# A change to a kernel

A Trainium2 kernel in raw Bass. Each change is traced through the code before it is run; then its result is given, and at the end why.

## The inputs

From the reference program:

~~~python
kernel_name = 'mk_adj_resnorm_d1_adj_r2_369131'
_drawn_inputs = setup_inputs
def setup_inputs(seed: int=0):
    np.random.seed(seed)
    _w = jnp.asarray
    def _rec_inputs():
        import jax
        import jax.numpy as jnp
        _gk = jax.random.key(seed)
        x = -9.806e-05 + 1 * jax.random.normal(jax.random.fold_in(_gk, 1), (8192, 128), jnp.float32)
        _a = jax.random.bernoulli(jax.random.fold_in(_gk, 2), 0.00195312, (8192, 8192))
        _a = jnp.logical_or(_a, jnp.swapaxes(_a, -1, -2))
        _a = jnp.logical_or(_a, jnp.eye(8192, dtype=bool))
        _af = _a.astype(jnp.float32)
        _af = _af * jax.random.uniform(jax.random.fold_in(_gk, 3), (8192, 8192), jnp.float32, 0.05, 1)
        adj = _af
        return (x, adj)
    x, adj = _rec_inputs()
    def _L0_gnn_setup():
        import jax, jax.numpy as jnp
        import numpy as np
        def _lap_mul(A, x):
            d = 1.0 / jnp.sqrt(jnp.sum(A, axis=-1))
            return d[:, None] * (A @ (d[:, None] * x))
        key = jax.random.key(seed)
        k1, k2, k3, k4, k5, k6 = jax.random.split(key, 6)
        N, D_IN, D_OUT = (2048, 128, 128)
        x = jax.random.normal(k1, (N, D_IN), dtype=jnp.float32)
        A = jax.random.uniform(k2, (N, N), dtype=jnp.float32)
        s1 = 1.0 / np.sqrt(D_IN)
        W1 = jax.random.uniform(k3, (D_IN, D_OUT), minval=-s1, maxval=s1, dtype=jnp.float32)
        b1 = jax.random.uniform(k4, (D_OUT,), minval=-s1, maxval=s1, dtype=jnp.float32)
        W2 = jax.random.uniform(k5, (D_IN, D_OUT), minval=-s1, maxval=s1, dtype=jnp.float32)
        b2 = jax.random.uniform(k6, (D_OUT,), minval=-s1, maxval=s1, dtype=jnp.float32)
        return {'x': x, 'A': A, 'W1': W1, 'b1': b1, 'W2': W2, 'b2': b2, 'sigma': 1, 'k': 4}
    _L0_gnn_all = _L0_gnn_setup()
    _L0_gnn_in = {k: v for k, v in _L0_gnn_all.items() if k in ('W1', 'b1', 'W2', 'b2')}
    del _L0_gnn_all
    return {'x': x, 'adj': adj, 'L0_gnn_W1': _L0_gnn_in['W1'], 'L0_gnn_b1': _L0_gnn_in['b1'], 'L0_gnn_W2': _L0_gnn_in['W2'], 'L0_gnn_b2': _L0_gnn_in['b2']}
def setup_inputs(seed=0):
    import zlib
    import numpy as np
    out = dict(_drawn_inputs(seed))
    spreads = {}
    factors = {}
    for name, (base, spread) in spreads.items():
        noise = np.random.default_rng([zlib.crc32(name.encode()), seed]).standard_normal(out[name].shape)
        drawn = base * np.exp(spread * noise) if base else spread * noise
        out[name] = jnp.asarray(drawn.astype(out[name].dtype))
    for name, factor in factors.items():
        out[name] = (out[name] * factor).astype(out[name].dtype)
    return out
~~~

## The kernel

This version passes the check below. Parts that the changes do not touch are left out, as marked.

~~~python
from contextlib import ExitStack
import concourse.bass as bass
from concourse import mybir
P = 128
N = 8192
D = 128
NB = N // P
SB = 1024
NS = N // SB
BS = SB // P
HP = P // 2
HSB = SB // 2
CH = 512
HB = BS // 2
RING = 3
TOPK = 4
EPS_D2 = 1e-10
EPS_LN = 1e-5
ALU = mybir.AluOpType
ACT = mybir.ActivationFunctionType
AX = mybir.AxisListType
F32 = mybir.dt.float32
# ... lines 23 to 25 left out
TILES_A = NS * NS
TILES_B = NS * (NS - 1) // 2
QB = NS * (NS + 1) // 2
QC = QB + TILES_B
def gnn_kernel(nc, at, xt, x, w12, b1, b2, out, q_dram, xw2_dram, z_dram):
    with ExitStack() as ctx:
        def sb(name, shape, dt=F32):
            return ctx.enter_context(nc.sbuf_tensor(name, shape, dt))
        def sem(name):
            return ctx.enter_context(nc.semaphore(name))
        ring_at = -(-nc.sbuf_base // 32) * 32
        ring = sb("ring", [P, RING, BS, SB])
        Y = sb("Y", [P, NB, D])
        U_at = -(-nc.sbuf_base // 32) * 32
        U = sb("U", [P, N])
# ... lines 41 to 86 left out
        S = part[:, 0, NB * TOPK:2 * NB * TOPK].rearrange("p (b k) -> p b k", k=TOPK)
        topi = part[:, 0, 2 * NB * TOPK:3 * NB * TOPK].bitcast(U32).rearrange("p (b k) -> p b k", k=TOPK)
# ... lines 89 to 92 left out
        G = gath.rearrange("p (q k d) -> p q k d", q=2, k=TOPK)
        ps = ctx.enter_context(nc.psum_tensor("ps", [P, 8, CH], F32))
        PROD, BC, SMALL = 0, 4, 6
# ... lines 96 to 146 left out
        z_staged = sem("z_staged")
        scores_done = sem("scores_done")
        max_done = sem("max_done")
        row_free = sem("row_free")
# ... lines 151 to 165 left out
        Z_OPS, SPLIT_OPS, F_OPS, LN_OPS = 8, 5, 5, 11
        SHARE = 1
        PARTS = 2 * NS - 1
        def products_before(n):
            if n >= TILES_A:
                return QB + n - TILES_A
            i, r = divmod(n, NS)
            return i * (i + 1) // 2 + max(0, r - (NS - 1 - i))
        def over(column, n):
            return column.rearrange("p (b a) -> p b a", a=1).to_broadcast([P, BS, n])
        def plain(engine):
            engine.sem_inc(passed, 1)
# ... lines 178 to 181 left out
        def _(sp):
            for dst, src in ((w12s[:, :], w12), (b1s[:, :], b1), (b2r, b2)):
                sp.dma_start(dst, src).then_inc(consts_in, 16)
            for q in range(2):
                cols = slice(q * N // 2, (q + 1) * N // 2)
                sp.dma_start(xt_all[:, cols], xt[:, cols]).then_inc(xt_in[q], 16)
            def pass_on(slot, h, turn):
                sp.wait_ge(half_sem[2 * slot + h], turn * 16 + 16)
                sp.sem_inc(half_loaded, 1)
            def load(slot, h, tile):
                sp.dma_start(ring[:, slot, h * HB:(h + 1) * HB, :],
                             at[tile, :, h * HB:(h + 1) * HB, :]).then_inc(half_sem[2 * slot + h], 16)
            tiles = [(i, r) for i in range(NS) for r in range(NS)]
            for n, (i, r) in enumerate(tiles):
                for h in range(2):
                    if n:
                        pass_on((n - 1) % RING, h, (n - 1) // RING)
                    if n >= RING:
                        sp.wait_ge(part_done, min(2 * (n - RING) + h + 1, 2 * TILES_A))
                        if products_before(n - RING + 1):
                            sp.wait_ge(w_used[h], products_before(n - RING + 1))
                    load(n % RING, h, i * NS + r)
            for h in range(2):
                pass_on((TILES_A - 1) % RING, h, (TILES_A - 1) // RING)
            def pass_quarter(k, turn):
                sp.wait_ge(quarter_sem[k], turn * 16 + 16)
                sp.sem_inc(quarter_loaded, 1)
            def load_tile(u, tile, fresh=False):
                for k in range(4):
                    if not (fresh and k < 2):
                        pass_quarter((k - 2) % 4, u + (-1 if k < 2 else 0))
                    if isinstance(u, int) and u == 0:
                        sp.wait_ge(part_done, 2 * TILES_A - 4)
                        sp.wait_ge(w_used[1], products_before(TILES_A - 2))
                    else:
                        sp.wait_ge(hi_ready, u * 4 + (k - 3))
                        sp.wait_ge(lo_ready, u * 4 + (k - 3))
                        if k == 3:
                            sp.wait_ge(lo_shared, u)
                    sp.dma_start(raw[:, 2 * k:2 * k + 2, :], at[tile, :, 2 * k:2 * k + 2, :]).then_inc(quarter_sem[k], 16)
            load_tile(0, (NS - 2) * NS, True)
            for m in range(2, NS):
                u0 = m * (m - 1) // 2
                with sp.Fori(0, m) as r:
                    load_tile(r + u0, r + (NS - 1 - m) * NS)
            for k in (2, 3):
                pass_quarter(k, TILES_B - 1)
            for h in range(2):
                sp.wait_ge(staged[h], QC)
                sp.wait_ge(y_lo_ready[h], TILES_B)
                sp.wait_ge(xw2_stored[h], NB // HB // 2 * 16)
            sp.dma_start(Y.rearrange("p (s b) d -> p s (b d)", b=HB),
                         xw2_dram.rearrange("s p c -> p s c")).then_inc(xw2_loaded, 16)
            load_tile(TILES_B, 0, True)
            sp.wait_ge(z_stored, 16 * NS)
            sp.wait_ge(z_step, Z_OPS * NS)
            z_nodes = z_dram.rearrange("(b p) (t d) -> b (p t) d", p=HP, t=2)
            def load_zi(b, q):
                sp.dma_start(zi[:, q, :], z_nodes[bass.ds(b, 1), :, :].rearrange("a p d -> (a p) d")
                             ).then_inc(zi_sem[q], 16)
            for q in range(2):
                load_zi(q, q)
            with sp.Fori(1, NB // 2) as g:
                for q in range(2):
                    sp.wait_ge(diff_done, g * 2 + (q - 1))
                    load_zi(g * 2 + q, q)
            with sp.Fori(1, NS * NS) as c:
                load_tile(c + TILES_B, c)
            for k in (2, 3):
                pass_quarter(k, TILES_B + NS * NS - 1)
        @block.tensor
        def _(pe):
            def open_sums(row):
                if not (isinstance(row, int) and row < 2):
                    pe.wait_ge(sum_kept, row - 1)
                for c in range(2):
                    pe.matmul(ps[:, (row % 2) * 2 + c, :], zeros[:, 0:P], zeros[:, :], start=True, stop=False,
                              skip_group_check=True)
            def product(q, n, row, close=False):
                for c in range(2):
                    for b in range(BS):
                        if c == 0 and b % HB == 0:
                            pe.wait_ge(half_loaded, n * 2 + (1 + b // HB))
                            pe.wait_ge(staged[b // HB], q + 1)
                        mm = pe.matmul(ps[:, (row % 2) * 2 + c, :], ystage[:, b // HB, b % HB, :],
                                       ring[:, n % RING, b, c * CH:(c + 1) * CH],
                                       start=False, stop=(b == BS - 1), skip_group_check=True)
                        if c == 1 and b % HB == HB - 1:
                            mm.then_inc(w_used[b // HB], 1)
            def product_of_parts(q, row):
                u = q - QB if isinstance(q, int) else q + (-QB)
                for k in range(4):
                    h = k // 2
                    pe.wait_ge(hi_ready, u * 4 + (k + 1))
# ... lines 276 to 281 left out
                    for c in range(2):
                        for b in (2 * k, 2 * k + 1):
                            for y, a in ((0, a_hi), (0, a_lo), (1, a_hi)):
                                mm = pe.matmul(ps[:, (row % 2) * 2 + c, :], y_parts[:, h, y, b % HB, :],
                                               a[:, b, c * CH:(c + 1) * CH],
                                               start=False, stop=(k == 3 and b == BS - 1 and y == 1),
                                               skip_group_check=True)
                    mm.then_inc(parts_used, 1)
            def close_sums(q, of_parts=True):
                if not of_parts:
                    pe.wait_ge(w_used[1], q + 1)
                else:
                    pe.wait_ge(parts_used, (q + (1 - QB)) * 4)
                pe.sem_inc(sum_done, 1)
            def spread_d(f):
                pe.wait_ge(diag_ready, f + 1)
                if f:
                    pe.wait_ge(split_step, SPLIT_OPS * f)
                for c in range(2):
                    mm = pe.matmul(ps[:, BC + c, :], ones[:, :],
                                   diag[:, c * HB:(c + 1) * HB, :].rearrange("p b i -> p (b i)"),
                                   start=True, stop=True)
                mm.then_inc(bc_done, 1)
            def squares(f):
                pe.wait_ge(zsq_ready, f + 1)
                for c in range(2):
                    mm = pe.matmul(ps[:, BC + c, :], ones[:, :], zsq[:, c * CH:(c + 1) * CH], start=True, stop=True)
                mm.then_inc(sq_done, 1)
                if f:
                    pe.wait_ge(zt_kept, f)
                for b in range(BS):
                    mm = pe.transpose(ps[:, SMALL + b // HB, (b % HB) * P:(b % HB + 1) * P],
                                      U[:, ((NS - 1 - f) * BS + b) * P:((NS - 1 - f) * BS + b + 1) * P], ident[:, :])
                mm.then_inc(zt_done, 1)
            pe.wait_ge(const_step, 5)
            pe.wait_ge(consts_in, 48)
            pe.matmul(ps[:, SMALL, 0:D], ones[0:1, :], b2r, start=True, stop=True).then_inc(b2_done, 1)
            with pe.Fori(0, NB // HB // 2) as g:
                for q in range(2):
                    pe.wait_ge(xts_ready, g * 2 + (q + 1))
                    pe.wait_ge(proj_kept, g * 4 + 2 * q)
                    for b in range(HB):
                        mm = pe.matmul(ps[:, 2 * q + b // 2, (b % 2) * 2 * D:(b % 2 + 1) * 2 * D],
                                       xts[:, q, b * P:(b + 1) * P], w12s[:, :], start=True, stop=True)
                    mm.then_inc(proj_done, 1)
            pe.wait_ge(proj_kept, 2 * NB // HB)
            pe.wait_ge(b2_kept, 1)
            for i in range(NS):
                q0 = i * (i + 1) // 2
                open_sums(i)
                if i:
                    with pe.Fori(0, i) as k:
                        product(k + q0, k + (NS * i + NS - 1 - i), i)
                pe.wait_ge(row_step, PARTS * (i + 1))
# ... lines 336 to 363 left out
            with pe.Fori(0, NB // 2) as g:
                for q in range(2):
                    pe.wait_ge(z_staged, g * 4 + (2 * q + 2))
                    for cc in range(NS):
                        pair = 2 * (cc % 4)
                        pe.wait_ge(z_lo_ready, cc + 1)
                        pe.wait_ge(folded, g * (2 * NS) + (NS * q + cc + 1))
                        for c in range(2):
# ... lines 372 to 375 left out
                            mm = pe.matmul(ps[:, pair + c, :], negsel[:, :], sqp[:, cols], start=False, stop=True)
                        mm.then_inc(scores_done, 1)
            def turn(i):
                pe.wait_ge(sum_kept, i + (2 * NS))
                pe.wait_ge(ln_step, i * LN_OPS)
                for b in range(BS):
                    mm = pe.transpose(ps[:, BC + b // HB, (b % HB) * P:(b % HB + 1) * P],
                                      acc[:, b * P:(b + 1) * P], ident[:, :])
                mm.then_inc(turned, 1)
            pe.wait_ge(folded, 4 + NS * NB)
            def row_c(i, later):
                row = i + (2 * NS - 1)
                open_sums(row)
                product_of_parts(i * NS + QC, row)
                if later:
                    turn(i - 1)
                with pe.Fori(1, NS) as r:
                    product_of_parts(i * NS + r + QC, row)
                close_sums(i * NS + (QC + NS - 1))
# ... lines 395 to 399 left out
        def _(act):
            def stage(q, j):
                for h in range(2):
                    if not (isinstance(q, int) and q == 0):
                        act.wait_ge(w_used[h], q)
                    act.activation(ystage[:, h, :, :], Y[:, bass.ds(j * BS + h * HB, HB), :],
                                   ACT.Copy).then_inc(staged[h], 1)
            def stage_scaled(q, j):
                act.wait_ge(d_ready, j + 1)
                for h in range(2):
                    if q:
                        act.wait_ge(w_used[h], q)
                    for b in range(HB):
                        blk = j * BS + h * HB + b
                        ins = act.activation(ystage[:, h, b, :], Y[:, blk, :], ACT.Copy, scale=dn[:, blk:blk + 1])
                    ins.then_inc(staged[h], 1)
                act.wait_ge(staged[1], q + 1)
                act.sem_inc(diag_staged, 1)
            def first_of_weights(q, j, h):
                act.activation(y_parts[:, h, 0, :, :], Y[:, bass.ds(j * BS + h * HB, HB), :],
                               ACT.Copy).then_inc(staged[h], 1)
            def first_of_tile(u, k):
                act.wait_ge(quarter_loaded, u * 4 + (k + 1))
                if not (isinstance(u, int) and u == 0):
                    act.wait_ge(parts_used, u * 4 + (k - 3))
                act.activation(a_hi[:, 2 * k:2 * k + 2, :], raw[:, 2 * k:2 * k + 2, :],
                               ACT.Copy).then_inc(hi_ready, 1)
            def first_parts(q, j, between=None):
                u = q - QB if isinstance(q, int) else q + (-QB)
                for h in range(2):
                    if isinstance(u, int) and u == 0:
                        act.wait_ge(w_used[h], q)
                    else:
                        act.wait_ge(parts_used, u * 4 + (2 * h - 2))
                    first_of_weights(q, j, h)
                    for k in (2 * h, 2 * h + 1):
                        first_of_tile(u, k)
                    if h == 0 and between:
                        between()
            act.wait_ge(b2_done, 1)
            act.activation(b2b[:, 0, :], ps[:, SMALL, 0:D], ACT.Copy).then_inc(b2_kept, 1)
            def feed_xt(s, q):
                act.activation(xts[:, q, :], xt_all[:, bass.ds(s * CH, CH)], ACT.Copy).then_inc(xts_ready, 1)
            for q in range(2):
                act.wait_ge(xt_in[q], 16)
            for q in range(2):
                feed_xt(q, q)
            with act.Fori(0, NB // HB // 2) as g:
                for q in range(2):
                    both = ps[:, 2 * q:2 * q + 2, :].rearrange("p c (b w d) -> p (c b) w d", w=2, d=D)
# ... lines 450 to 460 left out
            for i in range(NS):
                q0 = i * (i + 1) // 2
                if i > 1:
                    with act.Fori(1, i) as k:
                        stage(k + q0, k)
                act.wait_ge(rnat_done, i + 1)
# ... lines 467 to 474 left out
            def square(f):
                act.wait_ge(z_step, Z_OPS * (f + 1))
                if f:
                    act.wait_ge(sq_done, f)
                act.activation(zsq, U[:, (NS - 1 - f) * SB:(NS - f) * SB],
                               ACT.Square).then_inc(zsq_ready, 1)
            def store_z(f):
                act.wait_ge(zt_done, f + 1)
                if f:
                    act.wait_ge(z_stored, 16 * f)
                act.activation(z_rows.rearrange("p b d -> p (b d)"),
                               ps[:, SMALL:SMALL + 2, :].rearrange("p c i -> p (c i)"), ACT.Copy).then_inc(zt_kept, 1)
                act.wait_ge(zt_kept, f + 1)
                act.dma_start(z_dram[(NS - 1 - f) * HSB:(NS - f) * HSB, :].rearrange(
                    "(b p) (t d) -> (p t) b d", p=HP, t=2), z_rows).then_inc(z_stored, 16)
            for m in range(1, NS):
                q0 = QB + m * (m - 1) // 2
                for k in range(min(m, 3)):
                    first_parts(q0 + k, NS - m + k, (lambda: square(m - 1)) if k == 2 else None)
                if m < 3:
                    square(m - 1)
                if m > 3:
                    with act.Fori(3, m) as k:
                        first_parts(k + q0, k + (NS - m))
                store_z(m - 1)
            square(NS - 1)
            store_z(NS - 1)
            act.wait_ge(sum_kept, 2 * NS - 1)
            act.wait_ge(parts_used, 4 * TILES_B)
            for j in range(NS):
                act.activation(z_hi[:, j * SB:(j + 1) * SB], U[:, j * SB:(j + 1) * SB], ACT.Copy
                               ).then_inc(z_hi_ready, 1)
            def keep_odd(b, cc):
                act.wait_ge(scores_done, b * NS + (cc + 1))
                act.wait_ge(folded, b * NS + (cc + 1))
                act.activation(odd[:, cc % 4, :], ps[:, 2 * (cc % 4):2 * (cc % 4) + 2, :].rearrange(
                    "p c (n t) -> p (c n) t", t=2)[:, :, 1], ACT.Copy).then_inc(odd_ready, 1)
            def square_diff(b, q):
                act.wait_ge(diff_done, b + 1)
                for c in range(2 * TOPK):
                    ins = act.activation(zg[q][:, c, :], zg[q][:, c, :], ACT.Square, accum_out=cand[q][:, c:c + 1])
                ins.then_inc(diff_squared, 1)
            for b in range(2):
                for cc in range(NS):
                    keep_odd(b, cc)
            with act.Fori(1, NB // 2) as g:
                for q in range(2):
                    for cc in range(NS):
                        keep_odd(g * 2 + q, cc)
                        if cc == 5:
                            square_diff(g * 2 + (q - 2), q)
            for q in range(2):
                square_diff(NB - 2 + q, q)
            for k in range(4):
                first_of_tile(TILES_B, k)
            act.wait_ge(dist_step, 1)
            act.activation(S, topv, ACT.Sqrt).then_inc(root_done, 1)
            act.wait_ge(root_done, 1)
            act.activation(S, S, ACT.Exp, scale=-0.5).then_inc(s_ready, 1)
            act.wait_ge(deg_step, 2)
            act.activation(d2n[:, :], d2n[:, :], ACT.Sqrt).then_inc(root_done, 1)
            def keep_sums(i):
                act.wait_ge(sum_done, i + (2 * NS))
                act.wait_ge(turned, i)
                act.activation(acc.rearrange("p (c i) -> p c i", c=2),
                               ps[:, bass.ds(((i + 1) % 2) * 2, 2), :], ACT.Copy).then_inc(sum_kept, 1)
            act.wait_ge(q_ready, 1)
            for h in range(2):
                act.wait_ge(parts_used, 4 * TILES_B)
                first_of_weights(QC, 1, h)
            with act.Fori(1, NS) as r:
                act.wait_ge(q_ready, r + 1)
                first_parts(r + QC, (r + 1) % NS)
            with act.Fori(1, NS) as i:
                first_parts(i * NS + QC, (i + 1) % NS)
                keep_sums(i - 1)
                with act.Fori(1, NS) as r:
                    first_parts(i * NS + r + QC, (i + 1 + r) % NS)
            keep_sums(NS - 1)
        @block.vector
        def _(dve):
            def sum_half(n, h):
                dve.wait_ge(half_loaded, n * 2 + (h + 1))
                dve.tensor_reduce(part[:, h, :],
                                  ring[:, n % RING, h * HB:(h + 1) * HB, :].rearrange("p b i -> p i b"),
                                  AX.X, ALU.add).then_inc(part_done, 1)
            with dve.Fori(0, NS) as i:
                dve.wait_ge(row_step, i * PARTS)
                sum_half(i * NS, 0)
                dve.wait_ge(rnat_done, i)
                sum_half(i * NS, 1)
                with dve.Fori(0, NS - 1) as r:
                    for h in range(2):
                        dve.wait_ge(row_step, i * PARTS + r * 2 + (h + 1))
                        sum_half(i * NS + r + 1, h)
            dve.wait_ge(rnat_done, NS)
            dve.wait_ge(b2_done, 1)
            def second_part(u, k):
                blocks = slice(2 * k, min(2 * k + 2, BS - SHARE))
                dve.wait_ge(hi_ready, u * 4 + (k + 1))
                dve.tensor_tensor(a_lo[:, blocks, :], raw[:, blocks, :], a_hi[:, blocks, :].bitcast(F32),
                                  ALU.subtract).then_inc(lo_ready, 1)
            def second_parts(u):
                for k in range(4):
                    second_part(u, k)
            def finish(f, c, fresh):
                sup = (f * (NS - 1) + (NS - 1)) % NS
                def z_op(k, instruction):
                    instruction.then_inc(z_step, 1)
                    dve.wait_ge(z_step, f * Z_OPS + (k + 1))
# ... lines 585 to 589 left out
                else:
                    dve.wait_ge(sum_done, f + NS)
                    z_op(4 * c, dve.tensor_tensor(ztmp[:, :], u, ps[:, ((f + 1) % 2) * 2 + c, :], ALU.add))
                    if c == 1:
                        dve.sem_inc(sum_kept, 1)
                z_op(4 * c + 1, dve.tensor_tensor(ztmp[:, :], ztmp[:, :], ps[:, BC + c, :], ALU.mult))
                z_op(4 * c + 2, dve.tensor_scalar(ztmp[:, :], ztmp[:, :], b1s[:, :], None, ALU.add))
                z_op(4 * c + 3, dve.scalar_tensor_tensor(out=u, in0=ztmp[:, :], scalar=0.1, in1=ztmp[:, :],
                                                         op0=ALU.mult, op1=ALU.max))
            def split(f):
                sup = (f * (NS - 1) + (NS - 1)) % NS
# ... lines 601 to 634 left out
            dve.wait_ge(sq_done, NS)
            dve.wait_ge(parts_used, 4 * TILES_B)
            dve.wait_ge(z_stored, 16 * NS)
            dve.sem_inc(row_free, 2)
            dve.wait_ge(split_step, SPLIT_OPS * NS)
            dve.wait_ge(zt_kept, NS)
            dve.sem_inc(folded, 4)
            def fold(b, q, chunks):
                for cc in chunks:
                    dve.wait_ge(odd_ready, b * NS + (cc + 1))
                    if cc == 0:
                        dve.wait_ge(row_free, b + 1)
                    even = ps[:, 2 * (cc % 4):2 * (cc % 4) + 2, :].rearrange("p c (n t) -> p (c n) t", t=2)[:, :, 0]
                    dve.tensor_tensor(rows[q][:, cc * CH:(cc + 1) * CH], even, odd[:, cc % 4, :], ALU.max
                                      ).then_inc(folded, 1)
            def best(b, q):
                dve.wait_ge(folded, b * NS + (NS + 4))
                plain(dve)
                dve.max(top8[:, q, :], rows[q]).then_inc(max_done, 1)
            def find(b, q):
                dve.wait_ge(max_done, b + 1)
                plain(dve)
                dve.max_index(idx8[:, q, :], top8[:, q, :], rows[q]).then_inc(row_free, 1)
            def keep_pairs(b, q):
                dve.wait_ge(row_free, b + 3)
                plain(dve)
                dve.tensor_copy(pairs[:, bass.ds(b, 1), :], idx8[:, q:q + 1, 0:TOPK]).then_inc(pair_ready, 1)
                dve.tensor_copy(gidx[:, q, :], idx8[:, q, 0:TOPK]).then_inc(pair_ready, 1)
            def negate(b, q):
                dve.wait_ge(diff_squared, b + 1)
                dve.tensor_scalar(ncand[:, :], cand[q], -1.0, None, ALU.mult).then_inc(f_step, 1)
            def order(b):
                dve.wait_ge(f_step, b * F_OPS + 1)
                plain(dve)
                dve.max(best8, ncand[:, :]).then_inc(f_step, 1)
            def place(b):
                dve.wait_ge(f_step, b * F_OPS + 2)
                plain(dve)
                dve.max_index(slot8, best8, ncand[:, :]).then_inc(f_step, 1)
            def keep_nearest(b):
                dve.wait_ge(f_step, b * F_OPS + 3)
                plain(dve)
                dve.tensor_copy(topv[:, bass.ds(b, 1), :], stat[:, 2:3, 0:TOPK]).then_inc(f_step, 1)
                dve.tensor_copy(topi[:, bass.ds(b, 1), :], stat[:, 3:4, 0:TOPK].bitcast(U32)).then_inc(f_step, 1)
                dve.wait_ge(f_step, b * F_OPS + 5)
            def decide(b, q):
                negate(b, q)
                order(b)
                place(b)
                keep_nearest(b)
            fold(0, 0, range(NS))
            fold(1, 1, (0, 1))
            best(0, 0)
            fold(1, 1, (2, 3, 4))
            find(0, 0)
            keep_pairs(0, 0)
            fold(1, 1, (5, 6, 7))
            with dve.Fori(1, NB // 2) as g:
                for q in range(2):
                    b = g * 2 + q
                    fold(b, q, (0,))
                    best(b - 1, 1 - q)
                    fold(b, q, (1, 2, 3, 4))
                    find(b - 1, 1 - q)
                    fold(b, q, (5,))
                    negate(b - 2, q)
                    keep_pairs(b - 1, 1 - q)
                    order(b - 2)
                    fold(b, q, (6,))
                    place(b - 2)
                    fold(b, q, (7,))
                    keep_nearest(b - 2)
            best(NB - 1, 1)
            find(NB - 1, 1)
            keep_pairs(NB - 1, 1)
            decide(NB - 2, 0)
            decide(NB - 1, 1)
            dve.tensor_scalar(topv, topv, -1.0, EPS_D2, ALU.mult, ALU.add).then_inc(dist_step, 1)
            flat = diag.rearrange("p b i -> p (b i)")
            c_f, p_f, w_step, term = (flat[:, t * NB * TOPK:(t + 1) * NB * TOPK].rearrange("p (b k) -> p b k", k=TOPK)
                                      for t in range(4))
            node = ztmp[:, 0:NB * TOPK].rearrange("p (b k) -> p b k", k=TOPK)
            maps = [0]
            def mapped(instruction):
                instruction.then_inc(map_step, 1)
                maps[0] += 1
                dve.wait_ge(map_step, maps[0])
            dve.wait_ge(row_free, NB + 2)
            second_part(TILES_B, 0)
            mapped(dve.tensor_copy(c_f, topi))
            mapped(dve.tensor_copy(p_f, pairs))
            mapped(dve.tensor_tensor(w_step[:, :, 1:TOPK], p_f[:, :, 1:TOPK], p_f[:, :, 0:TOPK - 1], ALU.subtract))
            mapped(dve.tensor_scalar(w_step[:, :, 1:TOPK], w_step[:, :, 1:TOPK], 2.0, -2.0, ALU.mult, ALU.add))
            mapped(dve.tensor_scalar(term, p_f[:, :, 0:1].to_broadcast([P, NB, TOPK]), 2.0, None, ALU.mult))
            mapped(dve.tensor_tensor(node, term, c_f, ALU.add))
            for k in range(1, TOPK):
                mapped(dve.tensor_scalar(term, c_f, 2.0 * k, None, ALU.is_ge))
                mapped(dve.tensor_tensor(term, term, w_step[:, :, k:k + 1].to_broadcast([P, NB, TOPK]), ALU.mult))
                mapped(dve.tensor_tensor(node, node, term, ALU.add))
            mapped(dve.tensor_copy(topi, node))
            dve.wait_ge(s_ready, 1)
            dve.tensor_reduce(d2n[:, :], S, AX.X, ALU.add).then_inc(deg_step, 1)
            dve.wait_ge(deg_step, 1)
            dve.tensor_tensor(d2n[:, :], d2n[:, :], rn[:, :], ALU.add).then_inc(deg_step, 1)
            second_part(TILES_B, 1)
            dve.wait_ge(root_done, 2)
            dve.reciprocal(d2n[:, :], d2n[:, :]).then_inc(deg_step, 1)
            dve.wait_ge(deg_step, 3)
            dve.wait_ge(xw2_loaded, 16)
            for j in [*range(1, NS), 0]:
                if j in (2, 4):
                    second_part(TILES_B, 1 + j // 2)
                yj = Y[:, j * BS:(j + 1) * BS, :]
                dve.tensor_tensor(yj, yj, over(d2n[:, j * BS:(j + 1) * BS], D), ALU.mult).then_inc(q_ready, 1)
            dve.tensor_copy(gidx[:, 0, :], topi[:, 0, :]).then_inc(gidx_ready, 1)
            def weighted_sum(row, col, blk, t, n):
                dve.wait_ge(g_sem[t], n * (16 * TOPK))
                gs = gsum[:, row % 2, bass.ds(col, 1), :].rearrange("p a d -> p (a d)")
                for k in range(TOPK):
                    sk = S[:, bass.ds(blk, 1), k:k + 1].rearrange("p a k -> p (a k)")
                    if k == 0:
                        dve.tensor_scalar(gs, G[:, t, k, :], sk, None, ALU.mult).then_inc(g_step, 1)
                    else:
                        dve.wait_ge(g_step, blk * TOPK + k)
                        dve.scalar_tensor_tensor(out=gs, in0=G[:, t, k, :], scalar=sk, in1=gs,
                                                 op0=ALU.mult, op1=ALU.add).then_inc(g_step, 1)
            def pair(i, rr, first=False, between=()):
                for t in range(2):
                    blk = i * BS + rr * 2 + t
                    if not (first and t == 0):
                        second_parts(blk + TILES_B)
                    if t == 1:
                        weighted_sum(i, rr * 2, blk - 1, 0, i * HB + rr + 1)
                    elif isinstance(rr, int) and rr == 0:
                        if not first:
                            weighted_sum(i + 1, BS - 1, blk - 1, 1, i * HB)
                    else:
                        weighted_sum(i, rr * 2 - 1, blk - 1, 1, i * HB + rr)
                    if not (first and t == 0):
                        dve.wait_ge(g_step, blk * TOPK)
                    dve.tensor_copy(gidx[:, 1 - t:2 - t, :],
                                    topi[:, bass.ds((blk + 1) % NB, 1), :]).then_inc(gidx_ready, 1)
                    for step in between[t:t + 1]:
                        step(i - 1)
            def ln(i, steps):
                for n, step in steps:
                    if n:
                        dve.wait_ge(ln_step, i * LN_OPS + n)
                    step().then_inc(ln_step, 1)
            def residual(i):
                dve.wait_ge(turned, i + 1)
                ln(i, [(0, lambda: dve.tensor_tensor(obuf.rearrange("p b d -> p (b d)"),
                                                     ps[:, BC:BC + 2, :].rearrange("p c i -> p (c i)"),
                                                     gsum[:, i % 2, :, :].rearrange("p b d -> p (b d)"), ALU.add)),
                       (1, lambda: dve.tensor_tensor(obuf, obuf, over(d2n[:, bass.ds(i * BS, BS)], D), ALU.mult))])
            def add_x(i):
                dve.wait_ge(x_loaded, (i + 1) * 16)
                ln(i, [(2, lambda: dve.tensor_tensor(xin, xin, b2b[:, :, :].to_broadcast([P, BS, D]), ALU.add)),
                       (3, lambda: dve.tensor_tensor(obuf, obuf, xin, ALU.add))])
            def centre(i):
                ln(i, [(4, lambda: dve.tensor_reduce(stat[:, 0, :], obuf, AX.X, ALU.add)),
                       (5, lambda: dve.tensor_scalar(stat[:, 1, :], stat[:, 0, :], 1.0 / D, None, ALU.mult)),
                       (6, lambda: dve.tensor_tensor(obuf, obuf, over(stat[:, 1, :], D), ALU.subtract))])
            def variance(i):
                dve.wait_ge(out_stored, i * 16)
                ln(i, [(7, lambda: dve.tensor_tensor(osq, obuf, obuf, ALU.mult)),
                       (8, lambda: dve.tensor_reduce(stat[:, 2, :], osq, AX.X, ALU.add)),
                       (9, lambda: dve.tensor_scalar(stat[:, 3, :], stat[:, 2, :], 1.0 / D, EPS_LN,
                                                     ALU.mult, ALU.add))])
            def scale_row(i):
                dve.wait_ge(rstd_ready, i + 1)
                dve.wait_ge(ln_step, i * LN_OPS + (LN_OPS - 1))
                dve.tensor_tensor(osq, obuf, over(stat[:, 3, :], D), ALU.mult).then_inc(ln_step, 1)
            pair(0, 0, True)
            with dve.Fori(1, HB) as rr:
                pair(0, rr)
            with dve.Fori(1, NS) as i:
                pair(i, 0, between=(lambda _: None, residual))
                pair(i, 1, between=(add_x, centre))
                pair(i, 2, between=(variance,))
                pair(i, 3, between=(scale_row,))
            weighted_sum(NS + 1, BS - 1, NB - 1, 1, NS * HB)
            dve.wait_ge(g_step, NB * TOPK)
            for step in (residual, add_x, centre, variance, scale_row):
                step(NS - 1)
        @block.gpsimd
        def _(pool):
# ... lines 822 to 833 left out
            def make_diag(f):
                if f:
                    pool.wait_ge(bc_done, f)
                j = NS - 1 - f
                pool.tensor_tensor(diag[:, :, :],
                                   ident[:, :].rearrange("p (a i) -> p a i", a=1).to_broadcast([P, BS, P]),
                                   over(dn[:, j * BS:(j + 1) * BS], P), ALU.mult).then_inc(diag_ready, 1)
            with pool.Fori(0, NS) as i:
                def add_part(done, s, fresh, h):
                    pool.wait_ge(part_done, done)
                    if fresh:
                        plain(pool)
                        pool.tensor_copy(rsum[:, :], part[:, h, :]).then_inc(row_step, 1)
                    else:
                        pool.wait_ge(row_step, s)
                        pool.tensor_tensor(rsum[:, :], rsum[:, :], part[:, h, :], ALU.add).then_inc(row_step, 1)
                pool.wait_ge(rnat_done, i)
                add_part(i * (2 * NS) + 1, i * PARTS, True, 0)
                with pool.Fori(0, NS - 1) as r:
                    add_part(i * (2 * NS) + r * 2 + 2, i * PARTS + r * 2 + 1, False, 1)
                    add_part(i * (2 * NS) + r * 2 + 3, i * PARTS + r * 2 + 2, False, 0)
# ... lines 855 to 858 left out
                pool.wait_ge(diag_staged, i + 1)
                pool.tensor_tensor(Y[:, cols, :], Y[:, cols, :], over(dn[:, cols], D), ALU.mult).then_inc(y_ready, 1)
            pool.wait_ge(xw2_stored[0], NB // HB // 2 * 16)
            pool.wait_ge(xw2_stored[1], NB // HB // 2 * 16)
            def second_of_weights(q, j, h):
                pool.wait_ge(staged[h], q + 1)
                pool.tensor_tensor(y_parts[:, h, 1, :, :], Y[:, bass.ds(j * BS + h * HB, HB), :],
                                   y_parts[:, h, 0, :, :].bitcast(F32), ALU.subtract).then_inc(y_lo_ready[h], 1)
            def share_of_tile(u):
                pool.wait_ge(hi_ready, u * 4 + 4)
                blocks = slice(BS - SHARE, BS)
                pool.tensor_tensor(a_lo[:, blocks, :], raw[:, blocks, :], a_hi[:, blocks, :].bitcast(F32),
                                   ALU.subtract).then_inc(lo_shared, 1)
            def second_share(q, j, between=()):
                for h in range(2):
                    second_of_weights(q, j, h)
                    for gather_one in between[2 * h:2 * h + 2]:
                        gather_one()
                share_of_tile(q - QB if isinstance(q, int) else q + (-QB))
            make_diag(0)
            for m in range(1, NS):
                q0 = QB + m * (m - 1) // 2
                second_share(q0, NS - m)
                make_diag(m)
                if m > 1:
                    with pool.Fori(1, m) as k:
                        second_share(k + q0, k + (NS - m))
            pool.wait_ge(split_step, SPLIT_OPS * NS)
            def double(b, q):
                for t, v in enumerate((z_hi, z_lo)):
                    zb = v[:, bass.ds(b * P, P)].bitcast(F32)
                    pool.tensor_tensor(zst[:, q, t, :], zb, zb, ALU.add).then_inc(z_staged, 1)
            def gather_pairs(b, q, ks):
                for k in ks:
                    if k == 0:
                        pool.wait_ge(pair_ready, b * 2 + 2)
                        plain(pool)
                    pool.indirect_dma_start(zg[q][:, 2 * k:2 * k + 2, :].rearrange("p c d -> p (c d)"), None, z_dram,
                                            bass.IndirectOffsetOnAxis(ap=gidx[:, q, k:k + 1], axis=0)
                                            ).then_inc(zg_sem[q], 16)
            def difference(b, q, n):
                pool.wait_ge(zg_sem[q], n * (16 * TOPK))
                pool.wait_ge(zi_sem[q], n * 16)
                pool.tensor_tensor(zg[q], zg[q], zi[:, q:q + 1, :].to_broadcast([P, 2 * TOPK, D]), ALU.subtract
                                   ).then_inc(diff_done, 1)
            pool.wait_ge(z_lo_ready, 1)
            for q in range(2):
                double(q, q)
            pool.wait_ge(z_lo_ready, NS)
            with pool.Fori(0, NB // 2) as g:
                for q in range(2):
                    pool.wait_ge(scores_done, g * (2 * NS) + NS * (q + 1))
                    double((g * 2 + (q + 2)) % NB, q)
                    gather_pairs(g * 2 + q, q, range(TOPK))
                    difference(g * 2 + q, q, g + 1)
            def gather(i, r, t, k):
                if k == 0:
                    pool.wait_ge(gidx_ready, i * BS + r + 1)
                    plain(pool)
                pool.indirect_dma_start(G[:, t, k, :], None, q_dram,
                                        bass.IndirectOffsetOnAxis(ap=gidx[:, t, k:k + 1], axis=0)
                                        ).then_inc(g_sem[t], 16)
            def tile_and_block(i, r, t):
                second_share(i * NS + r + QC, (i + r + 1) % NS,
                             [lambda k=k: gather(i, r, t, k) for k in range(TOPK)])
            pool.wait_ge(row_free, NB + 2)
            second_share(QC, 1)
            for j0, j1, t in ((1, HB + 1, HB), (HB + 1, NS, NS - 1), (0, 1, NS)):
                pool.wait_ge(q_ready, t)
                pool.dma_start(q_dram[j0 * SB:j1 * SB, :].rearrange("(b p) d -> p b d", p=P),
                               Y[:, j0 * BS:j1 * BS, :]).then_inc(q_stored, 16)
            second_share(QC + 1, 2)
            pool.wait_ge(q_stored, 16 * 3)
            for t in range(2):
                for k in range(TOPK):
                    gather(0, t, t, k)
            def load_x(i):
                pool.wait_ge(ln_step, i * LN_OPS)
                plain(pool)
                pool.dma_start(xin, x_rows[bass.ds(i, 1), :, :, :].rearrange("i p b d -> (i p) b d")
                               ).then_inc(x_loaded, 16)
            def root(i):
                pool.wait_ge(ln_step, i * LN_OPS + (LN_OPS - 1))
                pool.tensor_tensor(stat[:, 3, :], stat[:, 3, :], mhalf[:, 0:BS], ALU.pow).then_inc(rstd_ready, 1)
            def store(i):
                pool.wait_ge(ln_step, (i + 1) * LN_OPS)
                plain(pool)
                pool.dma_start(out_rows[bass.ds(i, 1), :, :, :].rearrange("i p b d -> (i p) b d"),
                               osq).then_inc(out_stored, 16)
            load_x(0)
            with pool.Fori(1, HB) as rr:
                for t in range(2):
                    tile_and_block(0, rr * 2 + t, t)
            with pool.Fori(1, NS) as i:
                for r in range(BS):
                    tile_and_block(i, r, r % 2)
                    if r == 4:
                        root(i - 1)
                store(i - 1)
                load_x(i)
            root(NS - 1)
            store(NS - 1)
            pool.wait_ge(out_stored, 16 * NS)
def kernel(x, adj, L0_gnn_W1, L0_gnn_b1, L0_gnn_W2, L0_gnn_b2):
    import numpy as np
    import concourse.bacc as bacc
    from concourse.bass_utils import run_bass_kernel_spmd
    a = np.asarray(adj).reshape(NS, SB, NS, BS, P).transpose(0, 2, 4, 3, 1)
    tiles = np.empty((NS * NS, P, BS, SB), a.dtype)
    for i in range(NS):
        for r in range(NS):
            tiles[i * NS + r] = a[i, (i + 1 + r) % NS]
    x = np.ascontiguousarray(x)
    arrays = {
        "at": tiles,
        "xt": np.ascontiguousarray(x.T),
        "x": x,
        "w12": np.concatenate([np.asarray(L0_gnn_W1), np.asarray(L0_gnn_W2)], axis=1),
# ... lines 977 to 980 left out
    ins = [nc.dram_tensor(name, a.shape, F32, kind="ExternalInput").ap() for name, a in arrays.items()]
    out = nc.dram_tensor("out", [N, D], F32, kind="ExternalOutput").ap()
    q_dram = nc.dram_tensor("q_dram", [N, D], F32).ap()
    z_dram = nc.dram_tensor("z_dram", [N // 2, 2 * D], F32).ap()
    xw2_dram = nc.dram_tensor("xw2_dram", [NB // HB, P, HB * D], F32).ap()
# ... lines 986 to 989 left out
~~~

## The check

Each version is built for the chip and then run in the instruction-level simulator with its race detector on. The run must end, and the outputs must be finite and agree with the reference within bounds. A version can fail by a data race, a semaphore race, a deadlock, NaN or inf, wrong values, a read of memory that it has not written, or a refusal by the build. The simulator fills memory that was never written with NaN and refuses most reads of bytes that still belong to an earlier tile.

## Change 1, to the kernel above

~~~diff
--- before.py
+++ after.py
@@ -523,10 +523,12 @@
                         keep_odd(g * 2 + q, cc)
                         if cc == 5:
                             square_diff(g * 2 + (q - 2), q)
+            act.wait_ge(scores_done, NB * NS)
+            act.wait_ge(z_staged, 2 * NB)
+            for k in range(4):
+                first_of_tile(TILES_B, k)
             for q in range(2):
                 square_diff(NB - 2 + q, q)
-            for k in range(4):
-                first_of_tile(TILES_B, k)
             act.wait_ge(dist_step, 1)
             act.activation(S, topv, ACT.Sqrt).then_inc(root_done, 1)
             act.wait_ge(root_done, 1)
@@ -708,6 +710,8 @@
             find(NB - 1, 1)
             keep_pairs(NB - 1, 1)
             decide(NB - 2, 0)
+            dve.wait_ge(row_free, NB + 2)
+            second_parts(TILES_B)
             decide(NB - 1, 1)
             dve.tensor_scalar(topv, topv, -1.0, EPS_D2, ALU.mult, ALU.add).then_inc(dist_step, 1)
             flat = diag.rearrange("p b i -> p (b i)")
@@ -719,33 +723,31 @@
                 instruction.then_inc(map_step, 1)
                 maps[0] += 1
                 dve.wait_ge(map_step, maps[0])
-            dve.wait_ge(row_free, NB + 2)
-            second_part(TILES_B, 0)
+            def node_step(k):
+                mapped(dve.tensor_scalar(term, c_f, 2.0 * k, None, ALU.is_ge))
+                mapped(dve.tensor_tensor(term, term, w_step[:, :, k:k + 1].to_broadcast([P, NB, TOPK]), ALU.mult))
+                mapped(dve.tensor_tensor(node, node, term, ALU.add))
             mapped(dve.tensor_copy(c_f, topi))
             mapped(dve.tensor_copy(p_f, pairs))
             mapped(dve.tensor_tensor(w_step[:, :, 1:TOPK], p_f[:, :, 1:TOPK], p_f[:, :, 0:TOPK - 1], ALU.subtract))
             mapped(dve.tensor_scalar(w_step[:, :, 1:TOPK], w_step[:, :, 1:TOPK], 2.0, -2.0, ALU.mult, ALU.add))
             mapped(dve.tensor_scalar(term, p_f[:, :, 0:1].to_broadcast([P, NB, TOPK]), 2.0, None, ALU.mult))
             mapped(dve.tensor_tensor(node, term, c_f, ALU.add))
-            for k in range(1, TOPK):
-                mapped(dve.tensor_scalar(term, c_f, 2.0 * k, None, ALU.is_ge))
-                mapped(dve.tensor_tensor(term, term, w_step[:, :, k:k + 1].to_broadcast([P, NB, TOPK]), ALU.mult))
-                mapped(dve.tensor_tensor(node, node, term, ALU.add))
-            mapped(dve.tensor_copy(topi, node))
+            node_step(1)
             dve.wait_ge(s_ready, 1)
             dve.tensor_reduce(d2n[:, :], S, AX.X, ALU.add).then_inc(deg_step, 1)
             dve.wait_ge(deg_step, 1)
             dve.tensor_tensor(d2n[:, :], d2n[:, :], rn[:, :], ALU.add).then_inc(deg_step, 1)
-            second_part(TILES_B, 1)
+            node_step(2)
             dve.wait_ge(root_done, 2)
             dve.reciprocal(d2n[:, :], d2n[:, :]).then_inc(deg_step, 1)
             dve.wait_ge(deg_step, 3)
             dve.wait_ge(xw2_loaded, 16)
             for j in [*range(1, NS), 0]:
-                if j in (2, 4):
-                    second_part(TILES_B, 1 + j // 2)
                 yj = Y[:, j * BS:(j + 1) * BS, :]
                 dve.tensor_tensor(yj, yj, over(d2n[:, j * BS:(j + 1) * BS], D), ALU.mult).then_inc(q_ready, 1)
+            node_step(3)
+            mapped(dve.tensor_copy(topi, node))
             dve.tensor_copy(gidx[:, 0, :], topi[:, 0, :]).then_inc(gidx_ready, 1)
             def weighted_sum(row, col, blk, t, n):
                 dve.wait_ge(g_sem[t], n * (16 * TOPK))
@@ -905,12 +907,15 @@
             for q in range(2):
                 double(q, q)
             pool.wait_ge(z_lo_ready, NS)
-            with pool.Fori(0, NB // 2) as g:
+            with pool.Fori(0, NB // 2 - 1) as g:
                 for q in range(2):
                     pool.wait_ge(scores_done, g * (2 * NS) + NS * (q + 1))
-                    double((g * 2 + (q + 2)) % NB, q)
+                    double(g * 2 + (q + 2), q)
                     gather_pairs(g * 2 + q, q, range(TOPK))
                     difference(g * 2 + q, q, g + 1)
+            for q in range(2):
+                gather_pairs(NB - 2 + q, q, range(TOPK))
+                difference(NB - 2 + q, q, NB // 2)
             def gather(i, r, t, k):
                 if k == 0:
                     pool.wait_ge(gidx_ready, i * BS + r + 1)
@@ -929,9 +934,11 @@
                                Y[:, j0 * BS:j1 * BS, :]).then_inc(q_stored, 16)
             second_share(QC + 1, 2)
             pool.wait_ge(q_stored, 16 * 3)
-            for t in range(2):
-                for k in range(TOPK):
-                    gather(0, t, t, k)
+            for k in range(TOPK):
+                gather(0, 0, 0, k)
+            second_share(QC + 2, 3, [lambda k=k: gather(0, 1, 1, k) for k in range(TOPK)])
+            for k in range(TOPK):
+                gather(0, 2, 0, k)
             def load_x(i):
                 pool.wait_ge(ln_step, i * LN_OPS)
                 plain(pool)
@@ -946,7 +953,8 @@
                 pool.dma_start(out_rows[bass.ds(i, 1), :, :, :].rearrange("i p b d -> (i p) b d"),
                                osq).then_inc(out_stored, 16)
             load_x(0)
-            with pool.Fori(1, HB) as rr:
+            tile_and_block(0, 3, 1)
+            with pool.Fori(2, HB) as rr:
                 for t in range(2):
                     tile_and_block(0, rr * 2 + t, t)
             with pool.Fori(1, NS) as i:
~~~

### Trace

1. The diff, hunk by hunk.
 - ACT: `first_of_tile(TILES_B, k)` for k 0..3 moves in front of the last two `square_diff` calls, behind new waits on `scores_done` and `z_staged`. It touches `a_hi`, `raw`, `quarter_loaded`, `parts_used`, `hi_ready`.
 - DVE: `wait_ge(row_free, NB + 2)` and `second_parts(TILES_B)` move between `decide(NB - 2, 0)` and `decide(NB - 1, 1)`. It touches `a_lo`, `lo_ready`.
 - DVE: the node steps are split into `node_step(1..3)` around the degree and Y-scaling work; the old scattered `second_part` calls go. It touches `term`, `node`, `topi`, `map_step`.
 - Pool: the KNN loop has one trip fewer, the wrapped `double` goes, and the last two blocks' gathers and differences follow it. It touches `zst`, `z_staged`, `zg`, `diff_done`.
 - Pool: `gather(0,1,1)` goes inside `second_share(QC + 2, 3)`, then `gather(0,2,0)`; `tile_and_block(0,3,1)` is peeled and the loop starts at 2.

2. ACT waits, with numbers. NS = 8, so TILES_B = 28, NB = 64. `scores_done` gets one increment per (block, cc): 64·8 = 512 = NB·NS, which is reachable. `z_staged`: two leading `double` calls give 4; the loop of 31 trips with 2 doubles of 2 increments gives 124; the total is 128 = 2·NB. PE's largest wait is `g*4 + 2q + 2` = 124 + 4 = 128. The counts meet.
 Can `z_staged` reach 128 without the last square_diffs? The last double is `double(63, 1)` at g = 30, q = 1, after `difference(60)`. That needs `keep_pairs(60)`, done by DVE in iteration 61, whose waits are on squares up to block 59. ACT issues those inside its loop. It is reachable.

3. `first_of_tile(28, k)` waits `act.wait_ge(quarter_loaded, u * 4 + (k + 1))`: 113, 114, 115, 116 for k = 0..3. `parts_used` of at most 112 is met, since `folded` was only opened after DVE waited `parts_used` for `4 * TILES_B`.
 Who raises `quarter_loaded`? Only SP's `pass_quarter`. After phase B the two closing calls `for k in (2, 3): pass_quarter(k, TILES_B - 1)` bring it to 4·28 = 112. This fits the start: `load_tile(0, ..., True)` passes quarters 0 and 1, each later tile passes 4, and the two closing calls finish.

4. `load_tile(TILES_B, 0, True)`: k = 0 and 1 pass nothing (fresh). k = 2 passes quarter 0 and k = 3 passes quarter 1, giving 114. Quarters 2 and 3 of tile 28 are DMAed but not passed here.
 Next on SP come the zi loads. `Fori(1, NB // 2)` waits on `diff_done` of at most 31·2 + 0 = 62. Pool reaches `difference(61)` in its loop trip g = 30. Block 61's `gather_pairs` needs `keep_pairs(61)` from DVE iteration 62, which needs squares up to block 60. ACT issues square 60 inside trip g = 31 at cc == 5, before its tail. So SP leaves this loop.

5. SP enters `Fori(1, NS*NS)` with c = 1, u = 29. At k = 0, `pass_quarter(2, 28)` gives 115. Then `sp.wait_ge(hi_ready, u * 4 + (k - 3))` = 113 and `sp.wait_ge(lo_ready, u * 4 + (k - 3))` = 113. Only after both does k = 1 run `pass_quarter(3, 28)`, giving 116.
 Thus the 116 that ACT wants for `first_of_tile(28, 3)` depends on `lo_ready` reaching 113.

6. Who brings `lo_ready` to 113? The printed increment is in `second_part`, four per tile. Twenty-eight phase-B tiles give 112, and the 113th is `second_part(28, 0)`. Some of phase B's DVE lines are left out. Yet SP uses `lo_ready` u·4+(k−3) as its permission to overwrite `raw`, and the count per tile is fixed by that, so 112 is the value on entry.
 In the changed DVE program, `second_parts(TILES_B)` stands after `decide(NB - 2, 0)`. The latter starts with `negate(62, 0)`, which does `dve.wait_ge(diff_squared, b + 1)` = 63.

7. Who brings `diff_squared` to 63? `square_diff` adds one per block. In ACT's loop, trips g = 1..31 square blocks 0..61, which is 62 increments. The 63rd is `square_diff(NB - 2, 0)` in the tail, which now sits after the `for k in range(4): first_of_tile(TILES_B, k)` loop.
 Does ACT pass that loop? k = 0, 1, 2 pass with 113, 114, 115. At k = 3 it stands at 116.
 The cycle is: ACT (`quarter_loaded` 116) on SP (`lo_ready` 113) on DVE (`diff_squared` 63) on ACT. The ScalarE and VectorE queues are strict FIFO by the Trainium skill's page "PSUM — Partial Sum Buffer", so no later `square_diff` can overtake the stalled copy.

8. Can something else break the cycle? Pool's `share_of_tile` raises `lo_shared`, not `lo_ready`. `decide(NB - 2, 0)` has no path around `negate`. In the earlier order ACT did both squares before tile 28, and DVE could then finish both `decide` calls and run `second_part(TILES_B, 0)` with `hi_ready` 113, which let SP pass quarter 3. The new order removes exactly that slack. No timing variation helps, because every link is a program-order dependence.

9. The remaining places. `a_hi` and `a_lo` overlays are left out. The new waits on `scores_done` and `z_staged` would cover PE and Pool readers of `z_hi`, and `row_free` = 66 covers `find(63)`, the last reader of `rows`; where the bytes lie is not shown.
 The node steps: `maps` counts in program order, and `topi` is written before the `gidx` copy, so `map_step` closes this one.
 Pool tail: `gather_pairs(62)` waits `pair_ready` 126. `keep_pairs(62)` follows `negate(61)`, which waits `diff_squared` 62, so block 60 was squared before `zg[0]` is overwritten. For block 63, `zg[1]` last held block 61, covered by the same wait. `difference(..., NB // 2)` waits 32·64 on `zg_sem` and 512 on `zi_sem`, matching the issued DMAs.

10. Phase C gathers. `gather(0,1,1,0)` waits `gidx_ready` 2, raised in `pair(0, 0, True)` at t = 0. `gather(0,2,0,0)` waits 3, raised after `weighted_sum` of block 0 and `g_step` 4, so `G[:, 0]` is free. DVE there needs tile 29's `hi_ready`, and ACT's tile 29 needs nothing from the later Pool lines. Tiles QC+2, QC+3 and then 4..7 are each shared once. No second cycle appears, though execution never gets this far.

11. Weighing. The cycle of steps 3 to 7 rests on printed lines and holds on every schedule: ACT at `quarter_loaded` 116, SP at `lo_ready` 113, DVE at `diff_squared` 63. The possible overlay questions are weaker, and nothing printed makes them fail earlier. The forecast is a deadlock near the end of the neighbour search.

Verdict before the run: it deadlocks (chance of passing: 3 in 100).

### Result

The version deadlocked.

~~~text
DeadlockException: Deadlock detected!
simulate(): machine quiescent with 9 timeline(s) still parked — deadlock:
  Core 0: SP waits for DVE, DVE waits for ACT, ACT waits for SP.
  The program has branches, so an instruction said to be still to come may never run.
  Core 0: SP is stuck at I-9100 (FusedRegOps, just before kernel.py:221): lo_ready (Sem130) is 112 and must be >= 113. DVE I-6898 (TensorTensor, kernel.py:577) would add 1, but comes 9 instructions after I-6884, where DVE is stuck; 47 more instructions would add to it.
  Core 0: DVE is stuck at I-6884 (TensorScalarPtr, kernel.py:667): diff_squared (Sem161) is 62 and must be >= 63. ACT I-5769 (Activation, kernel.py:515) would add 1, but comes 9 instructions after I-5759, where ACT is stuck; 1 more instruction would add to it.
  Core 0: ACT is stuck at I-5759 (EventSemaphore, just before kernel.py:425): quarter_loaded (Sem128) is 115 and must be >= 116. SP I-1154 (EventSemaphore) adds 1 on each pass of its loop, and SP is stuck in that loop at I-9100; 5 more instructions would add to it.
  Core 0: PL is stuck at I-8406 (TensorTensor, kernel.py:867): staged0 (Sem120) is 64 and must be >= 65. ACT I-5787 (Activation, kernel.py:419) would add 1, but comes 25 instructions after I-5759, where ACT is stuck; 3 more instructions would add to it.
  Core 0: PE is stuck at I
~~~

## Trying a fix

Step 7 found it: SP short of `lo_ready` 113, DVE of `diff_squared` 63, ACT of `quarter_loaded` 116 (the PE line is cut). ACT must issue `square_diff(NB - 2, 0)` before `first_of_tile(TILES_B, 3)`; the square of block 63 can stay behind the tile.

~~~diff
--- before.py
+++ after.py
@@ -527,7 +527,8 @@
             act.wait_ge(z_staged, 2 * NB)
             for k in range(4):
+                if k == 3:
+                    square_diff(NB - 2, 0)
                 first_of_tile(TILES_B, k)
-            for q in range(2):
-                square_diff(NB - 2 + q, q)
+            square_diff(NB - 1, 1)
             act.wait_ge(dist_step, 1)
             act.activation(S, topv, ACT.Sqrt).then_inc(root_done, 1)
~~~

Square 62 needs `diff_done` 63, which Pool reaches without tile 28. DVE then finishes `decide(NB - 2, 0)` and raises `lo_ready` to 113, SP passes quarter 3, and ACT completes the tile before square 63. Counts are unchanged. The remaining risk lies in what ran never: the last blocks of `a_hi`, the early `a_lo` over unseen overlays, and the reordered gathers. Their printed waits close, so passing is likely. Chance of passing: 85 in 100.

The patched version passed the check.

The run confirms that the circle is gone and that nothing behind it fails the check (the patched version was not run on a chip). The patch cures the fault. It gives up having all four copies of tile 28 before square 62; quarters 0 to 2 and square 63 keep the new order. "ACT must issue" is too strong: `second_parts(TILES_B)` placed before `decide(NB - 2, 0)` would also break the circle (not run; which bytes `a_lo` shares is not shown).

## Why change 1 failed

A part that the loader announces only behind its waits for the next load inherits those waits, and they must not need the consumer's own later work. Before the change ACT squared the last two blocks first, which made the late announcement harmless.

The Trainium skill's "Debugging Trainium Hangs" lists unsatisfiable semaphore waits as a cause of hangs, so a chip would hang too (not run).

The trace in hindsight. The forecast was right, and steps 3 to 7 decided it. Step 6 took `lo_ready` = 112 on entry by inference, since part of phase B on DVE is left out; the message confirms 112. Pool's stall at `staged0` 64 of 65, in `second_share(QC, 1)`, shows that Pool got past the peeled gathers and differences of step 9. The overlay of `a_hi` and `a_lo`, left open there, and the phase C order of step 10 were not settled by the deadlocked run. The patched version keeps the new ACT waits, the DVE wait on `row_free` and the reordered gathers, and it passed, so for the simulator it answers both, the overlay only with the last copy of tile 28 behind square 62.

To carry over. When a consumer's work on a prefetched tile is moved ahead of other work, check when the loader announces each part of that tile. If the announcement comes inside the next tile's load, the waits that precede it there join the consumer's dependencies and may need the very work that was postponed.
